# A change to a kernel

A Trainium2 kernel in raw Bass. Each change is traced through the code before it is run; then its result is given, and at the end why.

## The inputs

From the reference program:

~~~python
kernel_name = 'mk_decoder_preln_d1_seqx_r4_4040d3'
~~~

The reference program's inputs, by name, type and shape:

~~~text
x: float32 [16, 128, 256]
ctx_1024: float32 [16, 128, 256]
L0_attn_w_q: float32 [256, 256]
L0_attn_w_k: float32 [256, 256]
L0_attn_w_v: float32 [256, 256]
L0_xattn_Wq: float32 [8, 128, 256]
L0_xattn_bq: float32 [8, 128]
L0_xattn_Wk: float32 [8, 128, 256]
L0_xattn_bk: float32 [8, 128]
L0_xattn_Wv: float32 [8, 128, 256]
L0_xattn_bv: float32 [8, 128]
L0_xattn_Wc: float32 [256, 1024]
L0_xattn_bc: float32 [256]
L0_ffn_rw1: float32 [256, 256]
L0_ffn_rb1: float32 [256]
L0_ffn_rw2: float32 [256, 8]
L0_ffn_rb2: float32 [8]
L0_ffn_ew1: float32 [8, 256, 512]
L0_ffn_eb1: float32 [8, 512]
L0_ffn_ew2: float32 [8, 512, 256]
L0_ffn_eb2: float32 [8, 256]
~~~

## The kernel

This version passes the check below. Parts that the changes do not touch are left out, as marked.

~~~python
from contextlib import ExitStack
import numpy as np
import concourse.bass as bass
from concourse import mybir
F32 = mybir.dt.float32
F16 = mybir.dt.float16
BF16 = mybir.dt.bfloat16
U32 = mybir.dt.uint32
ALU = mybir.AluOpType
ACT = mybir.ActivationFunctionType
AX = mybir.AxisListType.X
P = 128
B, L, D = 16, 128, 256
GB = 4
G = B // GB
TOK = GB * L
KC = D // P
H, DH = 8, 128
DILATIONS = (1, 1, 2, 2, 4, 4, 8, 8)
WIN = 64
E, HID = 8, 512
MC = HID // P
PARTS = E + E // 2
EPS = 1e-5
NEG = -1e30
UP = 256.0
DOWN = 1.0 / (UP * UP)
MID = 16.0
MID_DOWN = 1.0 / (MID * UP)
ATTN_SCALE = DOWN * DOWN / float(D) ** 0.5
ROW = 2 * D + 2 * E
def bc(ap, shape):
    return ap.to_broadcast(shape)
class Room:
    def __init__(self, ap):
        self.ap, self.at = ap, 0
    def take(self, a, b):
        view = self.ap[:, self.at:self.at + a * b].rearrange("p (a b) -> p a b", a=a)
        self.at += a * b
        assert self.at <= self.ap.shape[1]
        return view
def attention_phase(nc, shared, dram, debug_out=None):
# ... lines 43 to 48 left out
    with ExitStack() as ctx:
        def sb(name, shape, dt=F32):
            return ctx.enter_context(nc.sbuf_tensor(name, shape, dt))
        def bank(name):
            return ctx.enter_context(nc.psum_tensor(name, [P, 512], F32))
        def sem(name):
            return ctx.enter_context(nc.semaphore(name))
# ... lines 56 to 115 left out
        TPA, TPB, PJ, SC, OV, OP = 8, 7, 18, (8, 6), 2, 6
        PROJ = 14
        HALVES = (slice(0, GB // 2), slice(GB // 2, GB))
        LAST = ((("sc", SC[0] * G - 3), ("sc", SC[1] * G - 2)), (("pj", PJ * G), ("pj", PJ * G)))
# ... lines 120 to 170 left out
            def part(c):
                sp.dma_start(raw[c % 2][:], staged[:, c]).then_inc(raw_in[c % 2], 16)
            def keep_part(c):
                sp.wait_ge(part_lo, c + 1)
                sp.dma_start(split[:, c], halves[c % 2][:]).then_inc(halves_out[c % 2], 16)
                if c + 2 < PARTS:
                    part(c + 2)
            def context(g):
                sp.wait_ge(c_lo, g)
                sp.dma_start(cg[:], c_t[g]).then_inc(cg_in, 16)
            def tokens(g):
                sp.wait_ge(ov_free, OV * (g - 1) + 2)
                sp.wait_ge(op_free, OP * (g - 1) + 2)
                sp.dma_start(xg[:], x_t[g]).then_inc(xg_in, 16)
# ... lines 185 to 215 left out
        def _(pool):
# ... lines 217 to 219 left out
            def power(k, n, bs=slice(0, GB)):
                pool.wait_ge(ln[k]["var"], n + 1)
                pool.tensor_tensor(rstd[:, bs], veps[:, bs], nhalf[:, bs], ALU.pow).then_inc(ln[k]["pow"], 1)
            def front(g, r=None):
                for i, dst in enumerate((qr, kr)):
                    pool.wait_ge(pj_free[0], PJ * g + i + 1)
                    pool.wait_ge(pj_free[1], PJ * g + i + 1)
                    if r is not None:
                        pool.wait_ge(max1, g)
                    pool.tensor_tensor(dst[:, 0, :], rope[:, 0, :], rope[:, 2, :], ALU.add)
                    pool.tensor_tensor(dst[:, 1, :], rope[:, 3, :], rope[:, 1, :], ALU.subtract)\
                        .then_inc(rope_add, 1)
                    if i == 0 and r is not None:
                        power(3, r)
                power(2, g)
# ... lines 235 to 239 left out
            def back(g, more):
                for n in range(8):
                    if n == 0 and more:
                        power(1, g + 1)
                    if n >= 2:
                        pool.wait_ge((tpA_full, tpB_full)[n % 2],
                                     (TPA * g + 4, TPB * g + 3)[n % 2] + (n - 2) // 2 + 1)
                    pool.wait_ge(inv2_done, 8 * g + n + 1)
                    pool.tensor_tensor(pn2[:, n % 2], p2[:, n % 2],
                                       inv2[:, n % 2, :].unsqueeze(2).to_broadcast([P, 4, P]), ALU.mult)\
                        .then_inc(norm2, 1)
# ... lines 251 to 260 left out
        def _(act):
            copy = lambda out, in_, scale=1.0: act.activation(out, in_, ACT.Copy, scale=scale)
            def high(k, n, dst, bs=slice(0, GB)):
                act.wait_ge(ln[k]["xn"], n + 1)
                copy(dst, xn[:, bs]).then_inc(ln[k]["hi"], 1)
            def early(g, part):
                if part == 0:
                    act.wait_ge(cg_in, 16 * (g + 1))
                    copy(ch[:], cg[:], UP).then_inc(c_hi, 1)
                else:
                    act.wait_ge(tpA_full, TPA * (g - 1) + 4)
                    high(1, g, nh[:])
            def turned(g, part):
                act.wait_ge(tpA_full, TPA * g + 1 + part)
                copy((xTh, cTh)[part][:], tpA[:].bitcast(F16)).then_inc(tpA_free, 1)
# ... lines 276 to 288 left out
            def rows_high(r):
                act.wait_ge(row_out, 16 * r + 16)
                high(3, r, row[:, :, 0:D])
            def router(r, u0, u1):
                for m in range(KC):
                    act.wait_ge(sc_full[m], (u0, u1)[m] + 2)
                    act.activation(th[:, m, :], sc[m][:], ACT.Tanh, bias=rb1half[:, m:m + 1],
                                   scale=0.5 * DOWN).then_inc(r_tanh, 1)
            def gate_exp(r):
                act.wait_ge(gdiff, r + 1)
                act.activation(ge[:], gd[:], ACT.Exp).then_inc(gexp, 1)
            def part_high(r, k):
                c = k % 2
                act.wait_ge(raw_in[c], 32 * r + 16 * (k // 2) + 16)
                act.wait_ge(halves_out[c], 32 * r + 16 * (k // 2) + 16)
                copy(halves[c][:, :, 0, :], raw[c][:], UP).then_inc(part_hi, 1)
            def weights_high(i, q, src):
                act.wait_ge(q, 16)
                copy(w2h[:, :, 1024 * i:1024 * i + 1024], src, UP).then_inc(w2_hi, 1)
            def front(g, r=None):
                if r is not None:
                    part_high(r, 1)
                for i, (bank_, full, free, use) in enumerate(((ov, ov_full, ov_free, OV * g), (op, op_full, op_free, OP * g))):
# ... lines 312 to 315 left out
                project(g, 0, range(2))
                if r is not None:
                    part_high(r, 2)
                    rows_high(r)
# ... lines 320 to 329 left out
                copy(pT1[:], tpA[:]).then_inc(tpA_free, 1)
                if r is not None:
                    act.wait_ge(sc_full[0], SC[0] * r + 7)
                    copy(rTh[:], sc0[:].bitcast(F16)).then_inc(sc_free[0], 1)
                project(g, 1, range(1))
                if r is not None:
                    part_high(r, 3)
                project(g, 1, range(1, 4))
                if r is not None:
                    act.wait_ge(rope_add, 2 * g + 2)
                    router(r, SC[0] * r + 6, SC[1] * r + 4)
# ... lines 341 to 345 left out
                high(2, g, nh[:])
                project(g, 1, range(4 if r is not None else 6, 8))
                act.wait_ge(tpA_full, TPA * g + 4)
                copy(xTh[:], tpA[:].bitcast(F16)).then_inc(tpA_free, 1)
# ... lines 350 to 354 left out
            def up_high(i):
                act.wait_ge(up_in[i], 16)
                e = slice(E // 2 + 2 * i, E // 2 + 2 * i + 2)
                copy(up[:, e, :, 0, :].rearrange("p e m d -> p (e m) d"),
                     up_f[:, 2 * i:2 * i + 2, :].rearrange("p e (m d) -> p (e m) d", m=MC), UP).then_inc(up_hi, 1)
            def back(g, more):
                project(g, 2, range(5))
                for n in range(8 + 4):
                    if n >= 4:
# ... lines 364 to 368 left out
                        copy(oTh[:, (m // 2) % 2, hh:hh + 4, :].rearrange("p a b -> p (a b)"), pj[m % 2][:], MID)\
                            .then_inc(o_hi, 1)
                    if more and n == 8:
                        early(g + 1, 0)
                    if more and n == 11:
                        part_high(g, 0)
                        turned(g + 1, 0)
                    if not more and n in (4, 6):
                        up_high((4, 6).index(n))
                    if n >= 8:
# ... lines 379 to 387 left out
                    last.then_inc(sc_free[s], 1)
                    if more and n == 0:
                        early(g + 1, 1)
                if more:
# ... lines 392 to 406 left out
            def last_high(h):
                high(3, G - 1 + h, row[:, HALVES[h], 0:D], HALVES[h])
            def last_turned(h):
                act.wait_ge(tpA_full, TPA * G + h + 1)
                t = slice(h * 2 * P, (h + 1) * 2 * P)
                copy(rTh[:, :, t], tpA[:].bitcast(F16).rearrange("p (c t) -> p c t", c=KC)[:, :, t]).then_inc(tpA_free, 1)
            def last_hidden(h):
                for m in range(KC):
                    name, use = LAST[h][m]
                    act.wait_ge(banks[name][1][m], use + 1)
                    t = slice(h * 2 * P, (h + 1) * 2 * P)
                    act.activation(th[:, m, t], banks[name][0][m][:, 0:2 * P], ACT.Tanh, bias=rb1half[:, m:m + 1],
                                   scale=0.5 * DOWN).then_inc(last_tanh, 1)
# ... lines 420 to 428 left out
        def _(dve):
            def norm(k, n, src, bs=slice(0, GB)):
                for b in range(bs.start, bs.stop):
                    last = dve.bn_stats(stats[:, b, :], src[:, b, :])
                last.then_inc(ln[k]["stats"], 1)
                dve.wait_ge(ln[k]["stats"], n + 1)
                dve.sem_inc(waited, 1)
                for b in range(bs.start, bs.stop):
                    last = dve.bn_aggr(mv[:, b, :], stats[:, b, :])
                last.then_inc(ln[k]["aggr"], 1)
                dve.wait_ge(ln[k]["aggr"], n + 1)
                dve.tensor_scalar(veps[:, bs], mv[:, bs, 1], EPS, None, ALU.add).then_inc(ln[k]["var"], 1)
            def normed(k, n, src, bs=slice(0, GB)):
                dve.wait_ge(ln[k]["pow"], n + 1)
                dve.tensor_scalar(rstd_up[:, bs], rstd[:, bs], UP, None, ALU.mult).then_inc(ln[k]["rstd"], 1)
                dve.wait_ge(ln[k]["rstd"], n + 1)
                for b in range(bs.start, bs.stop):
                    last = dve.tensor_scalar(xn[:, b, :], src[:, b, :], mv[:, b, 0:1], rstd_up[:, b:b + 1],
                                             ALU.subtract, ALU.mult)
                last.then_inc(ln[k]["xn"], 1)
            def low(k, n, hi, dst, bs=slice(0, GB)):
                dve.wait_ge(ln[k]["xn"], n + 1)
                dve.wait_ge(ln[k]["hi"], n + 1)
                dve.tensor_tensor(dst, xn[:, bs], hi, ALU.subtract).then_inc(ln[k]["lo"], 1)
            def context_low(g):
                dve.wait_ge(c_hi, g + 1)
                dve.scalar_tensor_tensor(out=cl[:], in0=cg[:], scalar=UP, in1=ch[:], op0=ALU.mult,
                                         op1=ALU.subtract).then_inc(c_lo, 1)
            def early(g, part):
                if part == 0:
                    dve.wait_ge(xg_in, 16 * (g + 1))
                    norm(1, g, xg)
                elif part == 1:
                    normed(1, g, xg)
                elif part == 2:
                    context_low(g)
                else:
                    dve.wait_ge(tpB_full, TPB * (g - 1) + 3)
                    low(1, g, nh[:], nl[:])
            def turned(g, part):
                dve.wait_ge(tpB_full, TPB * g + 1 + part)
                dve.tensor_copy((xTl, cTl)[part][:], tpB[:].bitcast(F16)).then_inc(tpB_free, 1)
            def weights_low2(i, src):
                dve.wait_ge(w2_hi, i + 1)
                dve.scalar_tensor_tensor(out=w2l[:, :, 1024 * i:1024 * i + 1024], in0=src, scalar=UP,
                                         in1=w2h[:, :, 1024 * i:1024 * i + 1024], op0=ALU.mult,
                                         op1=ALU.subtract).then_inc(w2_lo, 1)
            def part_low(r, k):
                dve.wait_ge(part_hi, 4 * r + k + 1)
                dve.scalar_tensor_tensor(out=halves[k % 2][:, :, 1, :], in0=raw[k % 2][:], scalar=UP,
                                         in1=halves[k % 2][:, :, 0, :], op0=ALU.mult, op1=ALU.subtract).then_inc(part_lo, 1)
            def weights_low(i):
                dve.wait_ge(up_hi, i + 1)
                e = slice(E // 2 + 2 * i, E // 2 + 2 * i + 2)
                dve.scalar_tensor_tensor(out=up[:, e, :, 1, :].rearrange("p e m d -> p (e m) d"),
                                         in0=up_f[:, 2 * i:2 * i + 2, :].rearrange("p e (m d) -> p (e m) d", m=MC),
                                         scalar=UP, in1=up[:, e, :, 0, :].rearrange("p e m d -> p (e m) d"),
                                         op0=ALU.mult, op1=ALU.subtract).then_inc(up_lo, 1)
            def base_half(h):
                bs = HALVES[h]
                dve.wait_ge(ln[3]["xn"], G + h)
                dve.scalar_tensor_tensor(out=x2[:, bs], in0=xn[:, bs], scalar=1.0 / UP, in1=x2[:, bs], op0=ALU.mult,
                                         op1=ALU.add).then_inc(base_done, 1)
            def rows_low_half(h):
                bs = HALVES[h]
                low(3, G - 1 + h, row[:, bs, 0:D], row[:, bs, D:2 * D], bs)
            def last_turned(h):
                dve.wait_ge(tpB_full, TPB * G + h + 1)
                t = slice(h * 2 * P, (h + 1) * 2 * P)
                dve.tensor_copy(rTl[:, :, t], tpB[:].bitcast(F16).rearrange("p (c t) -> p c t", c=KC)[:, :, t])\
                    .then_inc(tpB_free, 1)
            def last_hidden(h):
                t = slice(h * 2 * P, (h + 1) * 2 * P)
                for m in range(KC):
                    name, use = LAST[h][m]
                    free = banks[name][2][m]
                    dve.wait_ge(last_tanh, KC * h + m + 1)
                    dve.tensor_scalar(xb[:, m, t], banks[name][0][m][:, 0:2 * P], DOWN, rb1s[:, m:m + 1],
                                      ALU.mult, ALU.add).then_inc(free, 1)
                    dve.wait_ge(free, use + 1)
                    dve.scalar_tensor_tensor(out=xb[:, m, t], in0=th[:, m, t], scalar=1.0, in1=xb[:, m, t],
                                             op0=ALU.add, op1=ALU.mult).then_inc(last_hid, 1)
            def rows_low(r):
                normed(3, r, x2)
                dve.wait_ge(ln[3]["xn"], r + 1)
                dve.scalar_tensor_tensor(out=x2[:], in0=xn[:], scalar=1.0 / UP, in1=x2[:], op0=ALU.mult,
                                         op1=ALU.add).then_inc(base_done, 1)
                low(3, r, row[:, :, 0:D], row[:, :, D:2 * D])
            def router_turned(r, u1):
                dve.wait_ge(sc_full[1], u1 + 1)
                dve.tensor_copy(rTl[:], sc1[:].bitcast(F16)).then_inc(sc_free[1], 1)
            def router(r, u0, u1):
                for m in range(KC):
                    dve.wait_ge(r_tanh, KC * r + m + 1)
                    dve.tensor_scalar(xb[:, m, :], sc[m][:], DOWN, rb1s[:, m:m + 1], ALU.mult, ALU.add)\
                        .then_inc(sc_free[m], 1)
                    dve.wait_ge(sc_free[m], (u0, u1)[m] + 2)
                    dve.scalar_tensor_tensor(out=xb[:, m, :], in0=th[:, m, :], scalar=1.0, in1=xb[:, m, :],
                                             op0=ALU.add, op1=ALU.mult).then_inc(r_hid, 1)
# ... lines 528 to 565 left out
            def front(g, r=None):
                cosb = cosT.unsqueeze(1).to_broadcast([P, GB, P])
                sinb = sinT.unsqueeze(1).to_broadcast([P, GB, P])
                for i in range(2):
                    if r is not None or i:
                        dve.wait_ge(rope_add, 2 * g + i)
                    for half in range(2):
# ... lines 573 to 596 left out
                dve.reciprocal(inv1[:], sum1[:]).then_inc(inv1_done, 1)
                if r is not None:
                    part_low(r, 1)
                    part_low(r, 2)
# ... lines 601 to 614 left out
                normed(2, g, x1)
                if r is not None:
                    router(r, SC[0] * r + 6, SC[1] * r + 4)
                low(2, g, nh[:], nl[:])
                if r is not None:
                    part_low(r, 3)
                dve.wait_ge(tpB_full, TPB * g + 3)
# ... lines 622 to 635 left out
            def back(g, more):
                def sums(n):
                    s = n % 2
                    dve.wait_ge(sc_free[s], (SC[0] * g + 1, SC[1] * g)[s] + n // 2 + 1)
                    if n >= 2:
                        dve.wait_ge(norm2, 8 * g + n - 1)
                    dve.reciprocal(inv2[:, s, :], sum2[:, s, :]).then_inc(inv2_done, 1)
                def transposed(m):
                    full, free, src = ((tpA_full, tpA_free, tpA), (tpB_full, tpB_free, tpB))[m % 2]
                    dve.wait_ge(full, ((TPA * g + 4), (TPB * g + 3))[m % 2] + m // 2 + 1)
                    if m >= 2:
                        dve.wait_ge(pj_full[m % 2], PJ * g + PROJ + m // 2)
                    dve.tensor_copy(pT2[:, m % 2].rearrange("p a b -> p (a b)"), src[:]).then_inc(free, 1)
                def outputs_low(m):
                    hh = 4 * (m % 2)
                    dve.wait_ge(o_hi, 8 * g + m + 1)
                    dve.scalar_tensor_tensor(out=oTl[:, (m // 2) % 2, hh:hh + 4, :].rearrange("p a b -> p (a b)"),
                                             in0=pj[m % 2][:], scalar=MID,
                                             in1=oTh[:, (m // 2) % 2, hh:hh + 4, :].rearrange("p a b -> p (a b)"),
                                             op0=ALU.mult, op1=ALU.subtract).then_inc(pj_free[m % 2], 1)
# ... lines 656 to 658 left out
                for n in range(8 + 5):
# ... lines 660 to 678 left out
                    if n in (2, 3, 4, 5, 6, 8):
                        sums(n - 1)
                    if more and n == 2:
                        early(g + 1, 3)
                    if 3 <= n < 10:
                        transposed(n - 2)
                    if n in (4, 5, 6, 8, 10, 11):
                        outputs_low(n - 4)
                    if not more and n in (8, 9):
                        weights_low(n - 8)
                    if more and n == 12:
                        part_low(g, 0)
                    if n in (7, 9, 11, 12):
# ... lines 692 to 696 left out
                        dve.scalar_tensor_tensor(out=x2[:, b, :], in0=op[:, 0:D], scalar=MID_DOWN, in1=x1[:, b, :],
                                                 op0=ALU.mult, op1=ALU.add).then_inc(op_free, 1)
                    if more and n == 10:
                        early(g + 1, 2)
                    if more and n in (11, 12):
                        turned(g + 1, n - 11)
                    if not more and n == 9:
                        dve.wait_ge(op_free, OP * g + 2 + 2)
                        norm(3, G - 1, x2, HALVES[0])
                    if not more and n == 10:
                        normed(3, G - 1, x2, HALVES[0])
                    if not more and n == 11:
                        rows_low_half(0)
                dve.wait_ge(op_free, OP * (g + 1))
# ... lines 711 to 739 left out
        def _(pe):
            def transposes(bankA, bankB, hi, lo, fullA, fullB, lows, n):
                for dst, src, full in ((bankA, hi, fullA), (bankB, lo, fullB)):
                    if full is fullB:
                        pe.wait_ge(lows, n)
                    view = dst[:].bitcast(F16)
                    for c in range(KC):
                        for b in range(GB):
                            last = pe.transpose(view[:, c * TOK + b * P:c * TOK + (b + 1) * P],
                                                src(b, c), identh[:])
                    last.then_inc(full, 1)
            def three(out, whi, wlo, xhi, xlo):
                terms = [(c, w, v) for c in range(KC) for w, v in ((whi, xhi), (whi, xlo), (wlo, xhi))]
                for i, (c, w, v) in enumerate(terms):
                    last = pe.matmul(out, w(c), v(c), start=(i == 0), stop=(i == len(terms) - 1))
                return last
            def turn_tokens(g, after=True):
                pe.wait_ge(ln[1]["hi"], g + 1)
                if after:
                    pe.wait_ge(tpA_free, TPA * g)
                    pe.wait_ge(tpB_free, TPB * g)
                transposes(tpA, tpB, lambda b, c: nh[:, b, c * P:(c + 1) * P],
                           lambda b, c: nl[:, b, c * P:(c + 1) * P], tpA_full, tpB_full, ln[1]["lo"], g + 1)
            def turn_context(g):
                pe.wait_ge(tpA_free, TPA * g + 1)
                pe.wait_ge(tpB_free, TPB * g + 1)
                pe.wait_ge(c_hi, g + 1)
                transposes(tpA, tpB, lambda b, c: ch[:, b, c * P:(c + 1) * P],
                           lambda b, c: cl[:, b, c * P:(c + 1) * P], tpA_full, tpB_full, c_lo, g + 1)
# ... lines 769 to 783 left out
            def turn_rows(r, u0, u1):
                pe.wait_ge(ln[3]["hi"], r + 1)
                pe.wait_ge(sc_free[0], u0)
                pe.wait_ge(sc_free[1], u1)
                transposes(sc0, sc1, lambda b, c: row[:, b, c * P:(c + 1) * P],
                           lambda b, c: row[:, b, D + c * P:D + (c + 1) * P], sc_full[0], sc_full[1],
                           ln[3]["lo"], r + 1)
            def router_hidden(r, u0, u1):
                pe.wait_ge(r1_hi, 2)
                pe.wait_ge(r1_lo, 1)
                pe.wait_ge(sc_free[0], u0 + 1)
                pe.wait_ge(sc_free[1], u1 + 1)
                for m in range(KC):
                    three(sc[m][:], lambda c: r1h[:, c, m * P:(m + 1) * P], lambda c: r1l[:, c, m * P:(m + 1) * P],
                          lambda c: rTh[:, c, :], lambda c: rTl[:, c, :]).then_inc(sc_full[m], 1)
            def logits(r, u0):
                pe.wait_ge(r_in, 64)
                pe.wait_ge(r_hid, KC * (r + 1))
                pe.wait_ge(sc_free[0], u0 + 2)
                for b in range(GB):
                    for m in range(KC):
                        last = pe.matmul(sc0[:, b * E:(b + 1) * E], xb[:, m, b * P:(b + 1) * P], rw2s[:, m, :],
                                         start=(m == 0), stop=(m == KC - 1))
                last.then_inc(sc_full[0], 1)
            def front(g, r=None):
                pe.wait_ge(tpA_free, TPA * g + 1)
                pe.wait_ge(tpB_free, TPB * g + 1)
                for i in range(4):
                    if r is None and i == 2:
                        turn_context(0)
                    if r is not None or i >= 2:
                        pe.wait_ge(pj_free[i % 2], PJ * g + i // 2)
                    three(pj[i % 2][:], lambda c: w1h[:, c, i * P:(i + 1) * P], lambda c: w1l[:, c, i * P:(i + 1) * P],
                          lambda c: xTh[:, c, :], lambda c: xTl[:, c, :]).then_inc(pj_full[i % 2], 1)
                first = ((ov, ov_full, ov_free, OV * g), (op, op_full, op_free, OP * g))
                for i, (bank_, full, free, use) in enumerate(first):
                    if r is not None:
                        pe.wait_ge(free, use)
                    for b in (2 * i, 2 * i + 1):
# ... lines 823 to 845 left out
                project(g, 0, range(4, 8))
                if r is not None:
                    turn_rows(r, SC[0] * r + 6, SC[1] * r + 4)
                else:
# ... lines 850 to 857 left out
                pe.wait_ge(tpA_free, TPA * g + 3)
                for i, (bank_, full, free, use) in enumerate(first):
                    pe.wait_ge(free, use + 1)
                    for b in (2 * i, 2 * i + 1):
# ... lines 862 to 864 left out
                project(g, 1, range(1, 4))
                if r is not None:
                    router_hidden(r, SC[0] * r + 6, SC[1] * r + 4)
                if r is None:
# ... lines 869 to 875 left out
                transposes(tpA, tpB, lambda b, c: nh[:, b, c * P:(c + 1) * P],
                           lambda b, c: nl[:, b, c * P:(c + 1) * P], tpA_full, tpB_full, ln[2]["lo"], g + 1)
                if r is not None:
                    logits(r, SC[0] * r + 6)
            def back(g, more):
# ... lines 881 to 883 left out
                def turn_quad(m):
                    dst, full, free, use = ((tpA, tpA_full, tpA_free, TPA * g + 4),
                                            (tpB, tpB_full, tpB_free, TPB * g + 3))[m % 2]
                    pe.wait_ge(norm2, 8 * g + m + 1)
                    pe.wait_ge(free, use + m // 2)
                    for i in range(4):
                        last = pe.transpose(dst[:, i * P:(i + 1) * P], pn2[:, m % 2, i, :], ident)
                    last.then_inc(full, 1)
                for n in range(8 + 4):
# ... lines 893 to 913 left out
                    if 4 <= n < 10:
                        turn_quad(n - 2)
                    if n == 2 or 4 <= n < 11:
                        m = max(n - 3, 0)
                        b, h0 = m // 2, 4 * (m % 2)
# ... lines 919 to 926 left out
                    if n == 3:
                        turn_quad(1)
                    if n == 11 and more:
                        turn_tokens(g + 1)
                    if n in (6, 8, 10, 11):
# ... lines 932 to 937 left out
                        for h in range(H):
                            for k, (o, w) in enumerate(((oTh, wch), (oTl, wch), (oTh, wcl))):
                                last = pe.matmul(op[:, 0:D], o[:, b % 2, h, :], w[:, h, :],
                                                 start=(h == 0 and k == 0), stop=(h == H - 1 and k == 2))
                        last.then_inc(op_full, 1)
                if more:
                    turn_context(g + 1)
            def keep_warm(bank_, count):
                for _ in range(count):
                    pe.matmul(bank_[:], still[:, 0:P], still[:], start=True, stop=True, skip_group_check=True)
# ... lines 948 to 974 left out
            def last_hidden(h):
                t = slice(h * 2 * P, (h + 1) * 2 * P)
                pe.wait_ge(tpA_free, TPA * G + h + 1)
                pe.wait_ge(tpB_free, TPB * G + h + 1)
                for m in range(KC):
                    name, use = LAST[h][m]
                    bank_, full, free = (x[m] for x in banks[name])
                    pe.wait_ge(free, use)
                    three(bank_[:, 0:2 * P], lambda c: r1h[:, c, m * P:(m + 1) * P], lambda c: r1l[:, c, m * P:(m + 1) * P],
                          lambda c: rTh[:, c, t], lambda c: rTl[:, c, t]).then_inc(full, 1)
            def last_logits(h):
                pe.wait_ge(last_hid, KC * (h + 1))
                for b in range(HALVES[h].start, HALVES[h].stop):
                    for m in range(KC):
                        last = pe.matmul(ov[:, b * E:(b + 1) * E], xb[:, m, b * P:(b + 1) * P], rw2s[:, m, :],
                                         start=(m == 0), stop=(m == KC - 1))
                return last
# ... lines 992 to 1001 left out
SLOTS = 3
STEPS = 6
LAG = 2
TILES = (B * L * 2 + E * (P - 1)) // P
TURNS = -(-TILES // STEPS)
TRAIL = 2 * LAG + SLOTS
assert TILES % SLOTS == 0 and STEPS % SLOTS == 0
SKIP = 8192
RW = ROW // 2
CONSTS = (("before", P), ("iota_p", P), ("iota_t", TILES), ("steps", B), ("less", E * E), ("token", B), ("iota8", E),
          ("ident", P), ("octal", STEPS))
def expert_phase(nc, shared, dram, out):
# ... lines 1014 to 1018 left out
    before, iota_p, iota_t, steps, less, token, iota8, _, octal = (cols[k] for k, _ in CONSTS)
    with ExitStack() as ctx:
        def sb(name, shape, dt=F32):
            return ctx.enter_context(nc.sbuf_tensor(name, shape, dt))
        def bank(name):
            return ctx.enter_context(nc.psum_tensor(name, [P, 512], F32))
        def sem(name):
            return ctx.enter_context(nc.semaphore(name))
# ... lines 1027 to 1035 left out
        over = sb("over", [P, E, B])
        ntiles, mixed, first, last_t, first_s = (sb("ntiles", [P, E]), sb("mixed", [P, E, E]), sb("first", [P, E]),
                                                 sb("last_t", [P, E]), sb("first_s", [P, E]))
        count = sb("count", [P, E])
# ... lines 1040 to 1043 left out
        ACT_ONES = 10
        ONES = (2 * B - ACT_ONES) // 2
# ... lines 1046 to 1080 left out
        tp_full, tp_free = sem("tp_full"), sem("tp_free")
        h_full, silu_done, h_hi, h_lo = (sem(n) for n in ("h_full", "silu_done", "h_hi", "h_lo"))
        y_full, y_free = sem("y_full"), sem("y_free")
        last_row = sem("last_row")
        z0_in, z1_in = ([sem(f"z{k}_in{g}") for g in range(G)] for k in range(2))
# ... lines 1086 to 1117 left out
        def _(pool):
            def gather(t):
                s = t % SLOTS
                if t >= SLOTS:
                    pool.wait_ge(tp_free, t - SLOTS + 1)
                pool.indirect_dma_start(got[s][:], None, rows,
                                        bass.IndirectOffsetOnAxis(src_row[:, t:t + 1], 0),
                                        bounds_check=B * L - 1, oob_is_err=False).then_inc(gathered[s], 16)
            def scatter(t):
                s = t % SLOTS
                if t == 0:
                    pool.wait_ge(dst_done, 1)
                pool.wait_ge(h_lo, min(t + LAG + 1, TILES))
                pool.wait_ge(y_free, t + 2)
                pool.indirect_dma_start(picked, bass.IndirectOffsetOnAxis(dst_row[:, t:t + 1], 0), ys[s][:], None,
                                        bounds_check=2 * B * L - 1, oob_is_err=False).then_inc(scattered[s], 16)
# ... lines 1134 to 1156 left out
            def silu(t, s, after=True):
                if after:
                    act.wait_ge(h_lo, t - SLOTS + 1)
                e = act.value_load(texp_i[0:1, bass.ds(t, 1)], min_val=0, max_val=E - 1)
                act.wait_ge(h_full, t + 1)
                for m in range(MC):
                    last = act.activation(hT[s][:, m, :], hb[s][:, m * P:(m + 1) * P], ACT.Silu,
                                          bias=b1[:, bass.ds(e * MC + m, 1)], scale=DOWN)
                last.then_inc(silu_done, 1)
                act.wait_ge(silu_done, t + 1)
                if after:
                    act.wait_ge(y_full, t - SLOTS + 1)
                act.activation(hTh[s][:], hT[s][:], ACT.Copy, scale=MID).then_inc(h_hi, 1)
            for t in range(TILES):
                silu(t, t % SLOTS, after=t >= SLOTS)
            for s in range(SLOTS):
                act.wait_ge(scattered[s], 16 * (TILES // SLOTS))
            for g in range(1, G, 2):
                act.dma_start(z[:, 1, g * GB:(g + 1) * GB], picked_t[1, g]).then_inc(z1_in[g], 16)
            for g in range(1, G, 2):
                act.wait_ge(fin_done, g + 1)
                act.dma_start(out_t[g], z[:, 0, g * GB:(g + 1) * GB]).then_inc(out_done, 16)
        @block.vector
        def _(dve):
            step = [0]
            def done(ins):
                step[0] += 1
                ins.then_inc(chain, 1)
                dve.wait_ge(chain, step[0])
            dve.sem_inc(y_free, 1)
            dve.tensor_scalar(gs[:], ge[:], 1.0, None, ALU.add)
            dve.tensor_copy(beforeh[:], before)
            dve.memset(onesh[:], 1.0)
            for k in range(2):
                ins = dve.tensor_tensor(hot[:, k], iota8.unsqueeze(1).to_broadcast([P, B, E]),
                                        eidx[:, :, k:k + 1].to_broadcast([P, B, E]), ALU.is_equal)
            done(ins)
            done(dve.tensor_tensor(both[:], hot[:, 0], hot[:, 1], ALU.add))
            dve.tensor_tensor(sign[:], eidx[:, :, 0], eidx[:, :, 1], ALU.is_lt)
            done(dve.reciprocal(g1[:], gs[:]))
            dve.tensor_scalar(sign[:], sign[:], 2.0, -1.0, ALU.mult, ALU.add)
            dve.tensor_copy(iotah[:], iota_p)
            done(dve.tensor_tensor(g2[:], ge[:], g1[:], ALU.mult))
            dve.tensor_tensor(m1[:], m1[:], g1[:].unsqueeze(2).to_broadcast([P, GB, E]), ALU.mult)
            dve.tensor_tensor(m2[:], m2[:], g2[:].unsqueeze(2).to_broadcast([P, GB, E]), ALU.mult)
            done(dve.tensor_tensor(signed[:, 0], sign[:], token, ALU.mult))
            dve.tensor_scalar(signed[:, 1], signed[:, 0], -1.0, None, ALU.mult)
            dve.tensor_tensor(row[:, :, 2 * D:ROW].bitcast(F32), m1[:], m2[:], ALU.add).then_inc(last_row, 1)
            dve.memset(texp_all[:], 0.0)
            dve.wait_ge(rank_full, 1)
            done(dve.tensor_copy(count[:], rank[:, B * E:(B + 1) * E]))
            done(dve.tensor_tensor(over[:], count[:].unsqueeze(2).to_broadcast([P, E, B]),
                                   steps.unsqueeze(1).to_broadcast([P, E, B]), ALU.is_gt))
            done(dve.tensor_reduce(ntiles[:], over[:], AX, ALU.add))
            done(dve.tensor_tensor(mixed[:], ntiles[:].unsqueeze(1).to_broadcast([P, E, E]),
                                   less.rearrange("p (a b) -> p a b", a=E), ALU.mult))
            done(dve.tensor_reduce(first[:], mixed[:], AX, ALU.add))
            done(dve.tensor_scalar(first_s[:], first[:], float(P), None, ALU.mult))
            done(dve.tensor_tensor(place[:], rank[:, 0:B * E].rearrange("p (b e) -> p b e", b=B),
                                   first_s[:].unsqueeze(1).to_broadcast([P, B, E]), ALU.add))
            done(dve.tensor_tensor(placed[:].rearrange("p k b e -> p k (b e)"),
                                   hot[:].rearrange("p k b e -> p k (b e)"),
                                   place[:].rearrange("p b e -> p (b e)").unsqueeze(1).to_broadcast([P, 2, B * E]),
                                   ALU.mult))
            done(dve.tensor_reduce(slot[:], placed[:].rearrange("p k b e -> p (k b) e"), AX, ALU.add))
            done(dve.tensor_copy(sloti[:], slot[:]))
            dve.tensor_scalar(ti[:], sloti[:], 7, None, ALU.arith_shift_right)
            done(dve.tensor_scalar(ri[:], sloti[:], P - 1, None, ALU.bitwise_and))
            dve.tensor_copy(tf[:], ti[:])
            dve.tensor_scalar(minus_r[:], ri[:, 0:ACT_ONES], -1.0, None, ALU.mult).then_inc(minus_done, 1)
            done(dve.tensor_copy(rf[:], ri[:]))
            dve.tensor_tensor(hot_t[:], iotah[:, 0:TILES].unsqueeze(1).to_broadcast([P, 2 * B, TILES]),
                              tf[:].unsqueeze(2).to_broadcast([P, 2 * B, TILES]), ALU.is_equal).then_inc(hot_t_done, 1)
            for q in range(ACT_ONES, 2 * B, ONES):
                dve.tensor_tensor(hot_r[:, q:q + ONES, :], iotah[:].unsqueeze(1).to_broadcast([P, ONES, P]),
                                  rf[:, q:q + ONES].unsqueeze(2).to_broadcast([P, ONES, P]), ALU.is_equal)\
                    .then_inc(row_ones, 1)
            dve.wait_ge(b2_hi, 1)
            dve.scalar_tensor_tensor(out=b2l[:], in0=b2f[0:E, :], scalar=UP, in1=b2[0:E, :], op0=ALU.mult,
                                     op1=ALU.subtract).then_inc(b2_lo, 1)
            dve.wait_ge(table_full, 1)
            done(dve.tensor_copy(inv[:], table[:, 0:TILES]))
            done(dve.scalar_tensor_tensor(out=mag[:], in0=inv[:], scalar=-1.0, in1=inv[:], op0=ALU.mult, op1=ALU.max))
            dve.tensor_scalar(src_row[:], mag[:], -1.0, 0.0, ALU.add, ALU.max).then_inc(idx_done, 1)
            done(dve.tensor_tensor(last_t[:], first[:], ntiles[:], ALU.add))
            done(dve.tensor_tensor(below[:], last_t[:].unsqueeze(1).to_broadcast([P, TILES, E]),
                                   iota_t.unsqueeze(2).to_broadcast([P, TILES, E]), ALU.is_le))
            done(dve.tensor_reduce(texp, below[:], AX, ALU.add))
            done(dve.tensor_scalar(texp, texp, float(E - 1), None, ALU.min))
            done(dve.tensor_copy(texp_i[:], texp))
            dve.sem_inc(texp_done, 1)
            done(dve.tensor_tensor(digits[:], texp_all[:].rearrange("p (i s) -> p i s", s=STEPS),
                                   octal.unsqueeze(1).to_broadcast([P, TURNS, STEPS]), ALU.mult))
            done(dve.tensor_reduce(packed[:], digits[:], AX, ALU.add))
            dve.tensor_copy(packed_i[:], packed[:]).then_inc(packed_done, 1)
            dve.tensor_scalar(size[:], mag[:], -1.0, None, ALU.add)
            dve.tensor_scalar(isneg[:], inv[:], 0.0, float(B * L), ALU.is_lt, ALU.mult)
            done(dve.tensor_scalar(iszero[:], inv[:], 0.0, float(SKIP), ALU.is_equal, ALU.mult))
            done(dve.tensor_tensor(dsum[:], size[:], isneg[:], ALU.add))
            dve.tensor_tensor(dst_row[:], dsum[:], iszero[:], ALU.add).then_inc(dst_done, 1)
            def hidden_low(t, k):
                s = k % SLOTS
                dve.wait_ge(h_hi, t + 1)
                dve.scalar_tensor_tensor(out=hTl[s][:], in0=hT[s][:], scalar=MID, in1=hTh[s][:], op0=ALU.mult,
                                         op1=ALU.subtract).then_inc(h_lo, 1)
            def take(t, k, after=True):
                s = k % SLOTS
                e = dve.value_load(texp_i[0:1, bass.ds(t, 1)], min_val=0, max_val=E - 1)
                dve.wait_ge(tp_full, t + 1)
                dve.tensor_copy(xt[s][:].rearrange("p a b -> p (a b)"), tp[:].bitcast(F16)[:, 0:4 * P])
                if after:
                    dve.wait_ge(y_free, t - STEPS + 2)
                dve.tensor_scalar(gate[k % STEPS][:], got[s][:].bitcast(F32)[:, bass.ds(e + D, 1)], MID_DOWN, None,
                                  ALU.mult).then_inc(tp_free, 1)
            def weigh(t, k, n, after=True):
                s = k % SLOTS
                if after:
                    dve.wait_ge(scattered[s], 16 * n)
                dve.wait_ge(y_full, t + 1)
                g = gate[k % STEPS]
                dve.tensor_scalar(ys[s][:], yb[s][:, 0:D], g[:], None, ALU.mult).then_inc(y_part, 1)
                dve.wait_ge(y_part, t + 1)
                dve.scalar_tensor_tensor(out=ys[s][:], in0=yb[s][:, D:2 * D], scalar=g[:], in1=ys[s][:],
                                         op0=ALU.mult, op1=ALU.add).then_inc(y_free, 1)
            take(0, 0, after=False)
            take(1, 1, after=False)
            done(dve.tensor_scalar(early[:], iota_t.rearrange("p (n s) -> p n s", s=SLOTS)[:, :, 0], first[:, E - 1:E], None,
                                   ALU.is_lt))
            done(dve.tensor_reduce(early_n[:], early[:], AX, ALU.add))
            dve.tensor_scalar(early_i[:], early_n[:], 16.0, 16.0, ALU.mult, ALU.max).then_inc(early_done, 1)
            for t in range(TILES + LAG):
                if t + 2 < TILES:
                    take(t + 2, t + 2, after=t + 2 >= STEPS)
                if t >= LAG:
                    weigh(t - LAG, t - LAG, (t - LAG) // SLOTS, after=t - LAG >= SLOTS)
                if t < TILES:
                    hidden_low(t, t)
            dve.wait_ge(base_in, 16)
            for g in range(G):
                b = slice(g * GB, (g + 1) * GB)
                dve.wait_ge(z0_in[g], 16)
                dve.tensor_tensor(z[:, 0, b], z[:, 0, b], base[:, b, :], ALU.add).then_inc(summed, 1)
            for g in range(G):
                b = slice(g * GB, (g + 1) * GB)
                dve.wait_ge(summed, g + 1)
                dve.wait_ge(z1_in[g], 16)
                dve.tensor_tensor(z[:, 0, b], z[:, 0, b], z[:, 1, b], ALU.add).then_inc(fin_done, 1)
        @block.tensor
        def _(pe):
            LOAD_AT = 4
            def keep_warm(count):
                for _ in range(count):
                    pe.matmul(hb[0][:], identh[:], identh[:].unsqueeze(1).to_broadcast([P, 4, P]), start=True, stop=True,
                              skip_group_check=True)
            keep_warm(6)
            pe.wait_ge(chain, 2)
            flat = both[:].rearrange("p b e -> p (b e)")
            pe.matmul(rank[:, 0:B * E], beforeh[:], flat, start=True, stop=True, skip_group_check=True)
            for b in range(B):
                n = B - b
                ins = pe.matmul(rank[:, (b + 1) * E:(B + 1) * E].rearrange("p (n e) -> p n e", n=n), onesh[:],
                                both[:, b:b + 1, :].to_broadcast([P, n, E]), start=False, stop=True,
                                skip_group_check=True)
            ins.then_inc(rank_full, 1)
            for n in range(4, 18):
                pe.wait_ge(chain, n)
                keep_warm(1)
            pe.wait_ge(hot_t_done, 1)
            keep_warm(6)
            pe.wait_ge(pay_done, 1)
            for q in range(2 * B):
                j = (q + ACT_ONES) % (2 * B)
                if j == 0:
                    pe.wait_ge(act_ones, 1)
                elif j >= ACT_ONES and (j - ACT_ONES) % ONES == 0:
                    pe.wait_ge(row_ones, (j - ACT_ONES) // ONES + 1)
                ins = pe.matmul(table[:, 0:TILES], hot_r[:, j, :], pay[:, j, :], start=(q == 0), stop=(q == 2 * B - 1))
            ins.then_inc(table_full, 1)
            keep_warm(6)
            pe.wait_ge(idx_done, 1)
            keep_warm(14)
            def turn(t, k, n):
                s = k % SLOTS
                pe.wait_ge(gathered[s], 16 * n)
                pe.wait_ge(tp_free, t)
                g = got[s][:].bitcast(F16)
                v = tp[:].bitcast(F16)
                for j in range(4):
                    ins = pe.transpose(v[:, j * P:(j + 1) * P], g[:, j * P:(j + 1) * P], identh[:])
                ins.then_inc(tp_full, 1)
            down_rows = down[:].rearrange("p e m k d -> p (e m k d)")
            up_rows = up[:].rearrange("p e m k d -> p (e m k d)")
            next_turn = ctx.enter_context(pe.register("next_turn"))
            def load(i):
                pe.reg_load(next_turn, packed_i[0:1, i:i + 1])
            def experts():
                w = pe.snap(next_turn, min_val=0, max_val=E ** STEPS - 1)
                return [(w >> (3 * k)) & (E - 1) for k in range(STEPS)]
            def step(t, k, e, before, first=False):
                s, q = k % SLOTS, (k - LAG) % SLOTS
                if e is not None:
                    pe.wait_ge(tp_free, t + 1)
                for m in range(MC):
                    j = 0
                    for c in range(KC) if e is not None else ():
                        for w, x in ((0, c), (0, KC + c), (1, c)):
                            at = e * (2 * MC * D) + ((c * HID + m * P) // D * 2 + w) * D + m * P % D
                            ins = pe.matmul(hb[s][:, m * P:(m + 1) * P], up_rows[:, bass.ds(at, P)], xt[s][:, x, :],
                                            start=(j == 0), stop=(j == 3 * KC - 1))
                            j += 1
                    if m == MC - 1 and e is not None:
                        ins.then_inc(h_full, 1)
                    if before is None:
                        continue
                    if m == 0:
                        pe.wait_ge(h_lo, t - LAG + 1)
                        if not first:
                            pe.wait_ge(y_free, t - LAG - SLOTS + 2)
                    at = before * (2 * MC * D) + m * 2 * D
                    pe.matmul(yb[q][:], hTh[q][:, m, :], down_rows[:, bass.ds(at, 2 * D)],
                              start=(m == 0), stop=False, skip_group_check=True)
                    pe.matmul(yb[q][:, 0:D], hTl[q][:, m, :], down_rows[:, bass.ds(at, D)],
                              start=False, stop=False, skip_group_check=True)
                if before is not None:
                    pe.matmul(yb[q][:, 0:D], pick[:, bass.ds(before * P, P)], b2[:], start=False, stop=True,
                              skip_group_check=True).then_inc(y_full, 1)
            turn(0, 0, 1)
            turn(1, 1, 1)
            pe.wait_ge(up_lo, 2)
            pe.wait_ge(split_in, 80)
            pe.wait_ge(packed_done, 1)
            load(0)
            before, own = None, experts()
            for t in range(TILES + LAG):
                k = t % STEPS
                if k == 0 and 0 < t < TILES:
                    before, own = own, experts()
                if t == LAG:
                    pe.wait_ge(b2_lo_in, 16)
                step(t, t, own[k] if t < TILES else None, (own[k - LAG] if k >= LAG else before[k - LAG]) if t >= LAG else None,
                     first=t - LAG < SLOTS)
                if k == LOAD_AT and t // STEPS + 1 < TURNS:
                    load(t // STEPS + 1)
                if t + 2 < TILES:
                    turn(t + 2, t + 2, (t + 2) // SLOTS + 1)
def extra_data(np, n, data):
    f = np.float32
    p = np.arange(P)
    row = lambda v: np.tile(np.asarray(v, f), (P, 1))
    up_w = n["L0_ffn_ew1"].reshape(E, KC, P, HID).transpose(2, 0, 1, 3).reshape(P, E, KC * HID)
    down_w = n["L0_ffn_ew2"].reshape(E, MC, P, D).transpose(2, 0, 1, 3).reshape(P, E, MC * D)
    data["staged"] = np.concatenate([down_w, up_w[:, 0:E // 2]], axis=1).reshape(P, PARTS, MC, D)
    data["late"] = up_w[:, E // 2:E]
    data["eb1"] = n["L0_ffn_eb1"].reshape(E, MC, P).transpose(2, 0, 1).reshape(P, E * MC)
    data["pick_expert"] = np.repeat(np.tile(16.0 * np.eye(E), (2, 1)), P, axis=1).astype(np.float16)
    data["pick_expert"] = np.concatenate([data["pick_expert"], np.zeros((P - 2 * E, E * P), np.float16)])
    data["eb2"] = np.concatenate([n["L0_ffn_eb2"], np.zeros((P - E, D), n["L0_ffn_eb2"].dtype)])
    data["disp"] = np.concatenate([
        (p[:, None] < p[None, :]).astype(f), row(p), row(np.arange(TILES)), row(P * np.arange(B)),
        row((np.arange(E)[None, :] < np.arange(E)[:, None]).reshape(-1)),
        (P * np.arange(B)[None, :] + p[:, None] + 1).astype(f), row(np.arange(E)), np.eye(P, dtype=f),
        row(float(E) ** np.arange(STEPS))], axis=1)
def build(nc, a, out):
    shared = {"rows": nc.dram_tensor("rows", [B * L, ROW // 2], U32, kind="Internal").ap(),
              "picked": nc.dram_tensor("picked", [2 * B * L, D], F32, kind="Internal").ap(),
              "base": nc.dram_tensor("resid", [B * L, D], F32, kind="Internal").ap(),
              "split": nc.dram_tensor("split", [P, PARTS, MC, 2, D], F16, kind="Internal").ap()}
    with ExitStack() as ctx:
        for name, shape, dt in (("eidx", [P, B, 2], F32),
                                ("dc", [P, sum(n for _, n in CONSTS)], F32), ("identh", [P, P], F16),
                                ("up_f", [P, E, KC * HID], F32), ("up", [P, E, MC, 2, D], F16),
                                ("down", [P, E, MC, 2, D], F16),
                                ("row", [P, GB, ROW], F16), ("ge", [P, GB], F32), ("gs", [P, GB], F32),
                                ("g1", [P, GB], F32), ("g2", [P, GB], F32), ("m1", [P, GB, E], F32),
                                ("m2", [P, GB, E], F32)):
            shared[name] = ctx.enter_context(nc.sbuf_tensor(name, shape, dt))
        for name in ("up_hi", "up_lo", "row_out", "base_out", "split_in"):
            shared[name] = ctx.enter_context(nc.semaphore(name))
        shared["up_in"] = [ctx.enter_context(nc.semaphore(f"up_in{i}")) for i in range(2)]
        at, shared["cols"] = 0, {}
        for name, n in CONSTS:
            shared["cols"][name] = shared["dc"][:, at:at + n]
            at += n
        attention_phase(nc, shared, tuple(a[k] for k in ("x", "ctx", "w1", "w2", "wc", "xbias", "bc", "rw1", "rb1", "rw2",
                                                         "rb2", "consts", "disp", "staged", "late")))
        expert_phase(nc, shared, tuple(a[k] for k in ("eb1", "eb2", "pick_expert")), out)
def shape_constants(np):
    f = np.float32
    i = np.arange(D // 2, dtype=f)
    theta = np.power(f(10000.0), (f(-2.0) * (i - f(1.0)) / f(D)).astype(f)).astype(f)
    ang = (np.arange(L, dtype=f)[:, None] * theta[None, :]).astype(f)
    q = np.arange(L)[:, None]
    k = np.arange(L)[None, :]
    masks = [np.where(k <= q, 0.0, NEG)]
    for d in (1, 2, 4, 8):
        off = k - q
        ok = (off % d == 0) & (off // d >= -((WIN - 1) // 2)) & (off // d <= WIN - 1 - (WIN - 1) // 2)
        masks.append(np.where(ok, 0.0, NEG))
    return np.concatenate([np.cos(ang).T, np.sin(ang).T] + masks, axis=1).astype(f)
def kernel(**inputs):
    import numpy as np
    import concourse.bacc as bacc
    from concourse.bass_utils import run_bass_kernel_spmd
    def chunks(a):
        return a.reshape(KC, P, -1).transpose(1, 0, 2)
    n = {k: np.asarray(v) for k, v in inputs.items()}
    wq, wk, wv = n["L0_attn_w_q"], n["L0_attn_w_k"], n["L0_attn_w_v"]
    data = {
        "x": n["x"],
        "ctx": n["ctx_1024"],
        "w1": chunks(np.concatenate([wq[0::2], wq[1::2], wk[0::2], wk[1::2], wv], axis=0).T),
        "w2": chunks(np.concatenate([n["L0_xattn_" + w].reshape(H * DH, D) for w in ("Wk", "Wv", "Wq")], axis=0).T),
        "wc": n["L0_xattn_Wc"].T.reshape(H, DH, D).transpose(1, 0, 2),
        "xbias": np.concatenate([n["L0_xattn_" + w].T for w in ("bq", "bk", "bv")], axis=1),
        "bc": n["L0_xattn_bc"],
        "rw1": chunks(n["L0_ffn_rw1"]),
        "rb1": n["L0_ffn_rb1"].reshape(KC, P).T,
        "rw2": chunks(n["L0_ffn_rw2"]),
        "rb2": n["L0_ffn_rb2"],
        "consts": shape_constants(np),
    }
    extra_data(np, n, data)
    nc = bacc.Bacc("TRN2", target_bir_lowering=False, num_devices=1)
    arrays, aps = {}, {}
    for name, a in data.items():
        arrays["in_" + name] = np.ascontiguousarray(a)
        aps[name] = nc.dram_tensor("in_" + name, a.shape, mybir.dt.from_np(a.dtype), kind="ExternalInput").ap()
    out = nc.dram_tensor("out", [B, L, D], F32, kind="ExternalOutput").ap()
    build(nc, aps, out)
    r = run_bass_kernel_spmd(nc, [arrays], core_ids=[0])
    return r.results[0]["out"]
~~~

## The check

Each version is built for the chip and then run in the instruction-level simulator with its race detector on. The run must end, and the outputs must be finite and agree with the reference within bounds. A version can fail by a data race, a semaphore race, a deadlock, NaN or inf, wrong values, a read of memory that it has not written, or a refusal by the build. The simulator fills memory that was never written with NaN and refuses most reads of bytes that still belong to an earlier tile.

## Change 1, to the kernel above

~~~diff
--- before.py
+++ after.py
@@ -1354,7 +1354,7 @@
                 return [(w >> (3 * k)) & (E - 1) for k in range(STEPS)]
             def step(t, k, e, before, first=False):
                 s, q = k % SLOTS, (k - LAG) % SLOTS
-                if e is not None:
+                if e is not None and t < 2:
                     pe.wait_ge(tp_free, t + 1)
                 for m in range(MC):
                     j = 0
@@ -1370,8 +1370,6 @@
                         continue
                     if m == 0:
                         pe.wait_ge(h_lo, t - LAG + 1)
-                        if not first:
-                            pe.wait_ge(y_free, t - LAG - SLOTS + 2)
                     at = before * (2 * MC * D) + m * 2 * D
                     pe.matmul(yb[q][:], hTh[q][:, m, :], down_rows[:, bass.ds(at, 2 * D)],
                               start=(m == 0), stop=False, skip_group_check=True)
~~~

### Trace

1. Hunks, in order.
 - Hunk 1, `step` on the tensor queue: `pe.wait_ge(tp_free, t + 1)` now runs only for t = 0 and 1. It stood before the up matmuls, which read `xt[s]` and write PSUM `hb[s]`, s = t % 3.
 - Hunk 2, same function: `pe.wait_ge(y_free, t - LAG - SLOTS + 2)` is removed. It stood before the matmuls that write PSUM `yb[q]`, q = (t-2) % 3. The `first` argument is now unused, which is legal.

2. Constants. TILES = (4096 + 8·127)//128 = 5112//128 = 39, SLOTS = 3, STEPS = 6, LAG = 2. The PE loop runs t = 0..40: `step(t)`, perhaps `load`, then `turn(t + 2)` only `if t + 2 < TILES`. The DVE loop per trip t is `take(t + 2)`, `weigh(t - 2)`, `hidden_low(t)`; `take(0)` and `take(1)` precede it. Increments: `take(n)` brings `tp_free` to n+1, `hidden_low(n)` brings `h_lo` to n+1, and `weigh(n)` brings `y_free` to n+2, since `dve.sem_inc(y_free, 1)` adds one at the start.

3. Does hunk 2 lose the protection of `yb[q]`? `step(t)` writes the bank that `weigh(t-5)` read. The removed threshold was t-3, which is exactly `weigh(t-5)` done. The remaining wait at m == 0 is `pe.wait_ge(h_lo, t - LAG + 1)`, so h_lo >= t-1, given by `hidden_low(t-2)` in DVE trip t-2. `weigh(t-5)` is in DVE trip t-3, before it.
 - t = 5: h_lo >= 4 is `hidden_low(3)`, trip 3; `weigh(0)` was in trip 2.
 - t = 20: h_lo >= 19 is `hidden_low(18)`, trip 18; `weigh(15)` was in trip 17.
 - t = 40: h_lo >= 39 is `hidden_low(38)`, trip 38; `weigh(35)` was in trip 37.
 The Trainium skill's VectorE page says that a held-back next op starts only after the pipe drains; its PSUM page calls the VectorE queue strict FIFO. Here `weigh(t-4)` also stands between, with `dve.wait_ge(y_part, t + 1)` for its own t, so a later engine-attached completion follows the earlier reads. The h_lo wait closes hunk 2.

4. Does hunk 1 lose the order from the write of `xt[s]` to its read? The writer is `take(t)`: `dve.tensor_copy(xt[s]...)`, then the gate op with `.then_inc(tp_free, 1)`. The reader is the up matmul with `xt[s][:, x, :]`. The other tp_free wait is in `turn(t)`: `pe.wait_ge(tp_free, t)`. Before `step(t)`, PE trip t-1 issued `turn(t+1)`, which waits tp_free >= t+1.
 - t = 0, 1: the direct wait remains.
 - t = 2: trip 1 ran `turn(3)`, wait tp_free >= 3, so `take(2)` is done.
 - t = 20: trip 19 ran `turn(21)`, wait >= 21. Closed.
 - t = 37: trip 36 ran `turn(38)`, wait >= 38. `take(37)` is done.
 - t = 38: trip 37 would run `turn(39)`, but 37 + 2 < 39 is false. No tp_free wait of 39 remains.

5. Is there some other order for t = 38? `take(38)` waits `tp_full >= 39`, raised by `turn(38)` at the end of PE trip 36, and runs in DVE trip 36. Meanwhile PE trip 37 runs `step(37)`, whose only wait is h_lo >= 36, given by `hidden_low(35)` in DVE trip 35, before `take(38)`. k = 37 % 6 = 1, so there is no load, and no `experts()` either. Trip 38 has k = 2, again neither. `step(38)` then enters m = 0 and issues six up matmuls reading `xt[2]` before it reaches `pe.wait_ge(h_lo, 37)`. That wait, given by `hidden_low(36)` after `take(38)`, would order m = 1..3 but comes too late for m = 0. Thus the DVE write of `xt[2]` by `take(38)` and the PE reads are unordered.

6. Is `hb[2]` also exposed at t = 38? `silu(35)` read it; `hidden_low(35)` waited h_hi >= 36, and h_lo >= 36 in `step(37)` carries that. Closed. `step(38)`'s write of `yb[0]` is covered as in step 3. The reverse order for `xt`, a later `take` overwriting, is still held by `tp_full` from `turn`, queued after the earlier matmuls.

7. Weighing: hunk 2 is redundant, and hunk 1 is redundant for every tile but the last. At t = 38 nothing orders the copy into `xt[2]` against the first up matmuls. `xt[2]` already holds tile 35, so there is no unwritten read; wrong values would be only a consequence of timing. A race detector should report the SBUF race first. All waits were only removed, so no deadlock is added.

Verdict before the run: it fails with a data race (chance of passing: 6 in 100).

### Result

The version failed with a data race.

~~~text
RaceCondition: Single-core race (core 0)
READ(xt2) without proper synchronization with prior op WRITE(xt2) which is DVE instruction #811, but this READ is only synchronized with DVE instructions through #810.
Prior Instruction I-5929 : DVE TensorCopy wait:S[tp_full]>=39 out=[dt.float16@xt2_set:[[512, 128], [1, 512]]] in=[dt.float16@rank_set:[[1024, 128], [1, 512]]] 
Current Instruction I-11941 :  PE Matmult out=[dt.float32@h2_set:[[512, 128], [1, 128]]] in=[dt.float16@xt2_set:[[512, 128], [1, 128]], dt.float16@up_set:R[PE_tmp_11939][[16384, 128], [1, 128]]] start_tensor_calc=True stop_tensor_calc=False tile_size=(128, 128) tile_position=(0, 0) 
~~~

## Trying a fix

Steps 4 and 5 found it. The copy waiting for `tp_full` >= 39 is `take(38)`, DVE #811; the `PE Matmult` reading `xt2` into `h2` is the first up matmul of `step(38)`, ordered only through #810. Tile 38 needs its own `tp_free` >= 39 wait before m = 0.

~~~diff
--- before.py
+++ after.py
@@ -1355,5 +1355,5 @@
             def step(t, k, e, before, first=False):
                 s, q = k % SLOTS, (k - LAG) % SLOTS
-                if e is not None and t < 2:
+                if e is not None and (t < 2 or t + 1 == TILES):
                     pe.wait_ge(tp_free, t + 1)
                 for m in range(MC):
~~~

At t = 38 the wait for `tp_free` >= 39 returns, and the gate op of `take(38)` that raises it follows the copy on the DVE queue. Tiles 2 to 37 keep the order from `turn(t + 1)`. The wait stood in the passing kernel, so no deadlock is likely. The remaining risk is a fault from the removed `y_free` wait, hidden so far; `h_lo` from `hidden_low(t-2)`, later than `weigh(t-5)`, should cover it. Chance of passing: 93 in 100.

The patched version passed the check.

The pass confirms that the wait for 39 closes the reported race. It shows no second fault from the removed `y_free` wait, which was not tested alone; the patched version was not run on a chip. The patch cures the fault and gives up the change only at t = 38. The waits at t = 0 and 1, kept from the change, add no order: `turn(1)` and `turn(2)` already wait for those counts.

## Why change 1 failed

A wait may go only where the order that remains, such as another wait ahead of the use on the same queue, still puts the earlier access before the later one. Before the change each `step(t)` up to t = 38 waited for its own `take(t)`; afterwards tiles 2 to 37 relied on `turn(t + 1)`, a cover that ends with the guard `if t + 2 < TILES`. The skill's overview says that engines run independently and synchronise only through semaphores, so a chip could read tile 35's old data in `xt[2]`; not run.

The trace in hindsight. The verdict was right. Step 5 decided it, and its values hold: k = 1 and 2, six matmuls at m = 0, and `h_lo` >= 37 too late.

Step 4 is false in "The other tp_free wait is in `turn(t)`": `gather` also has `pool.wait_ge(tp_free, t - SLOTS + 1)`. It reaches the tensor queue through `gathered`, but `gather(38)` waits only for 36, so it does not help.

Step 3's closing of the `yb` reuse agrees with the patched version, which passes without the `y_free` wait in `step`; that settles the simulator only.

To carry over. When a wait is dropped because a prefetch call for a later tile, issued ahead of the use, waits for the same count, check the last trips, where the prefetch guard stops the call. There, compare the remaining waits with the last producer's increment.
